# A change to a kernel

A Trainium2 kernel in raw Bass. Each change is traced through the code before it is run; then its result is given, and at the end why.

## The inputs

From the reference program:

~~~python
kernel_name = 'mk_xattn_ffn_d1_seqx_r2_35db0b'
~~~

The reference program's inputs, by name, type and shape:

~~~text
x: float32 [8, 1024, 512]
ctx_1024: float32 [8, 64, 512]
L0_xattn_ln_l_w: float32 [512]
L0_xattn_ln_l_b: float32 [512]
L0_xattn_ln_c_w: float32 [512]
L0_xattn_ln_c_b: float32 [512]
L0_xattn_Wq: float32 [512, 1024]
L0_xattn_Wkv: float32 [512, 2048]
L0_xattn_Wo: float32 [1024, 512]
L0_xattn_bo: float32 [512]
L0_ffn_clip_x: float32 [1]
L0_ffn_clip_down: float32 [1]
L0_ffn_w_gate: float32 [1408, 512]
L0_ffn_w_up: float32 [1408, 512]
L0_ffn_w_down: float32 [512, 1408]
~~~

## The kernel

This version passes the check below. Parts that the changes do not touch are left out, as marked.

~~~python
import numpy as np
import concourse.bass as bass
import concourse.mybir as mybir
from contextlib import ExitStack
fp32 = mybir.dt.float32
fp16 = mybir.dt.float16
bf16 = mybir.dt.bfloat16
i32 = mybir.dt.int32
ALU = mybir.AluOpType
ACT = mybir.ActivationFunctionType
AX = mybir.AxisListType
P = 128
# ... lines 13 to 17 left out
NG = NB * NTOK // GT
TT = GT // P
# ... lines 20 to 23 left out
FT = FF // P
# ... lines 25 to 42 left out
def rsqrt(nc, dve, y, v, t, sem, base, gain=1.0):
# ... lines 44 to 63 left out
        self.eng, self.sem, self.n = eng, sem, 0
# ... lines 65 to 70 left out
def attention(nc, ctx, sem, keep, vectors, ctx_in, wq, wkv, wo, x_in, w_gate, w_up, w_down, kv_d, fold_d, x1_d, gate_up_q, down_q):
    sb = lambda n, s, d: ctx.enter_context(nc.sbuf_tensor(n, s, d))
# ... lines 73 to 163 left out
    keep.done = dict(magic_set=magic_set, scores=scores, m_psum=m_psum, v_psum=v_psum, f_spilled=f_spilled, x1_stored=x1_stored, x1_seen=x1_seen)
# ... lines 165 to 189 left out
    def row_beside(s, t):
        if s + 1 == NG:
            return None
        return {6: 0, 7: 1}.get(t) if s == 1 else {3: 0, 4: 1, 6: 2, 7: 3}.get(t)
# ... lines 194 to 324 left out
    def on_gpsimd(pool):
# ... lines 326 to 331 left out
        def bias(g, t):
# ... lines 333 to 343 left out
        for t in range(TT):
            bias(0, t)
        for s in range(NG):
# ... lines 347 to 349 left out
            for t in range(1, KT):
                if s == 1:
                    if t == 1:
                        pool.wait_ge(prob_lo, 3)
                    elif t == 2:
                        pool.wait_ge(prob_lo, 5)
                    elif t == 3:
                        pool.wait_ge(y_lo, 4 * 2 + TT)
                add_up(s, t)
            if more:
                for t in range(TT):
                    bias(s + 1, t)
    def on_scalar(act):
# ... lines 363 to 375 left out
        def fold(s, u):
            if keys_folded_in(s) is not None:
                fold_key(keys_folded_in(s), u)
            elif values_folded_in(s) is not None:
                fold_value(values_folded_in(s), u)
        def cap(g, t):
# ... lines 382 to 389 left out
            nc.scalar.activation(E[:, g % 2, t], ring[t % 4][:], ACT.Relu, scale=keep.score_scale[:],
                                 bias=keep.score_bias[:, k:k + 1]).then_inc(capped, 1)
        def floor(g, t):
            act.wait_ge(capped, 8 * g + t + 1)
            nc.scalar.activation(E[:, g % 2, t], E[:, g % 2, t], ACT.Relu, scale=-1.0, bias=keep.bounds[:, 0:1]).then_inc(floored, 1)
        def exp(g, t):
            act.wait_ge(floored, 8 * g + t + 1)
            nc.scalar.activation(E[:, g % 2, t], E[:, g % 2, t], ACT.Exp, bias=keep.bounds[:, 1:2]).then_inc(exps, 1)
# ... lines 398 to 412 left out
        def scale_unit(u):
            act.wait_ge(f_known, u + 1)
            for k in range(2) if u < FT else range(1):
                part = slice(k * D, (k + 1) * D) if u < FT else slice(0, FF)
                nc.scalar.activation(raw[:, part], raw[:, part], ACT.Identity, scale=inv[:, k:k + 1], bias=magic[:, 0:1]).then_inc(f_scaled, 1)
# ... lines 418 to 436 left out
        def context_high(c):
# ... lines 438 to 440 left out
            nc.scalar.activation(cT[:, 0, c, :], ring[c][:], ACT.Identity, scale=ccol[:, 0, c:c + 1], bias=ccol[:, 1, c:c + 1]).then_inc(c_kept, 1)
        def context_full(c):
            act.wait_ge(c_turned, c + 1)
            nc.scalar.activation(cf[:, c], ring[c][:], ACT.Identity, scale=ccol[:, 0, c:c + 1], bias=ccol[:, 1, c:c + 1]).then_inc(c_kept, 1)
        def keep_q_rows():
            act.wait_ge(qb_ready, 1)
            for half, rows in ((1, pd), (0, misc)):
                nc.scalar.activation(q_bias_rows[:, half * 512:half * 512 + 512], rows[:], ACT.Copy).then_inc(q_rows_kept, 1)
# ... lines 449 to 455 left out
        nc.scalar.activation(warm[:], magic[:, 0:1], ACT.Identity)
# ... lines 457 to 566 left out
    def on_vector(dve):
# ... lines 568 to 585 left out
        def norm_rows(g, t):
            wait(dve, y_lo, 4 * g + t - 1)
            j = norm_slot(g)
            nc.vector.tensor_scalar(y[:, t % 2], x[:, g % 4, t], mv[:, j, t, 0:1], rs[:, j, t:t + 1], ALU.subtract, ALU.mult).then_inc(ln_y, 1)
        def low_y(g, t):
            dve.wait_ge(y_hi, 4 * g + t + 1)
            nc.vector.tensor_tensor(y16[:, t % 2, 1], y[:, t % 2], y16[:, t % 2, 0], ALU.subtract).then_inc(y_lo, 1)
        def fold_key(b, u):
            dve.wait_ge(m_hi, 8 * b + u + 1)
            nc.vector.scalar_tensor_tensor(M2[:, 1, u // 2, :, u % 2, :], ring[u % 4][:].rearrange("p (t u) -> p t u", t=KT),
                                           mcol[:, u // 2:u // 2 + 1], M2[:, 0, u // 2, :, u % 2, :], ALU.mult, ALU.subtract).then_inc(m_lo, 1)
        def fold_value(b, q):
            dve.wait_ge(v_hi, 8 * b + q + 1)
            nc.vector.scalar_tensor_tensor(stage[:, q // 2, 1, q % 2], value_product(b, q)[:], VALUE_GAIN, stage[:, q // 2, 0, q % 2],
                                           ALU.mult, ALU.subtract).then_inc(v_lo, 1)
        def fold(s, u):
            if keys_folded_in(s) is not None:
                fold_key(keys_folded_in(s), u)
            elif values_folded_in(s) is not None:
# ... lines 605 to 621 left out
        def low(g, t):
            dve.wait_ge(prob_hi, 8 * g + t + 1)
            nc.vector.tensor_tensor(probs(g, 1, t), E[:, g % 2, t], probs(g, 0, t), ALU.subtract).then_inc(prob_lo, 1)
        def take_sum(g, t):
# ... lines 626 to 628 left out
            xt, row = x[:, g % 4, t], keep.rows[:, TT * g + t]
            nc.vector.tensor_tensor_reduce(xt, po[t % 2][:], xt, keep.out_scale[:], -3e38,
                                           ALU.add, ALU.max, row[:, 2:3]).then_inc(outs_taken, 1)
        def take_stats(g, t):
            xt, row = x[:, g % 4, t], keep.rows[:, TT * g + t]
# ... lines 634 to 640 left out
            elif g == NG - 1:
# ... lines 642 to 659 left out
        def round_unit(u):
# ... lines 661 to 663 left out
            nc.vector.tensor_scalar(quant[:, 0:n], raw[:, 0:n], MAGIC, QMAX, ALU.subtract, ALU.min).then_inc(f_rounded, 1)
# ... lines 665 to 715 left out
        def weight_low(kind, c):
            k = (WK, WV)[kind]
            dve.wait_ge(w_hi, DC * kind + c + 1)
            nc.vector.scalar_tensor_tensor(w16[kind][:, 1, c], (wk32, wv32)[kind][:, c], sc[:, 0, k:k + 1], w16[kind][:, 0, c],
                                           ALU.mult, ALU.subtract).then_inc(w_lo, 1)
        def kv_low(kind, n):
            dve.wait_ge(kv_hi, IC * kind + n + 1)
            if kind == 0 and n < FIRST:
                nc.vector.scalar_tensor_tensor(half_of(kind, 1, n), pair_product(kind, n), sc[:, 0, WK:WK + 1], half_of(kind, 0, n),
                                               ALU.mult, ALU.subtract).then_inc(kv_lo, 1)
            else:
                nc.vector.tensor_tensor(half_of(kind, 1, n), pair_product(kind, n), half_of(kind, 0, n), ALU.subtract).then_inc(kv_lo, 1)
        def q_low(n):
            dve.wait_ge(q_hi, n + 1)
            nc.vector.scalar_tensor_tensor(keep.wqT16[:, 1, n, :], ring[n % 4][:], sc[:, 0, WQ:WQ + 1], keep.wqT16[:, 0, n, :],
                                           ALU.mult, ALU.subtract).then_inc(q_lo, 1)
        def wo_low(k):
            dve.wait_ge(o_hi, k + 1)
            nc.vector.scalar_tensor_tensor(keep.wo16[:, 1, 2 * k:2 * k + 2], wo32[:, 2 * k:2 * k + 2], sc[:, 0, WO:WO + 1],
                                           keep.wo16[:, 0, 2 * k:2 * k + 2], ALU.mult, ALU.subtract).then_inc(o_lo, 1)
# ... lines 736 to 770 left out
        def context_low(c):
# ... lines 772 to 774 left out
            nc.vector.tensor_tensor(cT[:, 1, c, :], cf[:, c], cT[:, 0, c, :], ALU.subtract).then_inc(c_lo, 1)
# ... lines 776 to 814 left out
        def context_centre():
            for t in range(TT):
                nc.vector.tensor_scalar(cx[:, t, :], cx[:, t, :], cmv[:, t, 0:1], cr[:, 0, t:t + 1], ALU.subtract, ALU.mult).then_inc(c_centred, 1)
        def split_q_bias():
# ... lines 819 to 821 left out
            for h in range(2):
                rows = slice(64 * h, 64 * h + 64)
                own = [q_parts_flat[rows, a].rearrange("p (j z s) -> p j z s", j=2, s=KS)[:, :, 0:16:5, :] for a in range(2)]
                spread = qb[rows, :].rearrange("p (j i s) -> p j i s", j=2, s=1).broadcast_to((64, 2, 4, KS))
                do(nc.vector.tensor_copy(own[0], spread))
                nc.vector.tensor_tensor(own[1], spread, own[0], ALU.subtract).then_inc(qb_split, 1)
# ... lines 828 to 1037 left out
        nc.vector.bn_aggr(keep.rows[:, TT * NG - 1, 0:2], st1[:, 0:2, :].rearrange("p k s -> p (k s)")).then_inc(x1_seen, 1)
        nc.vector.tensor_reduce(keep.ends[:, 3:4], xt, AX.X, ALU.min).then_inc(keep.row_known, 1)
    def on_tensor(pe):
        def ring_free(s, t):
            if s == 0:
                pe.wait_ge(m_lo, 4 + t + 1)
            elif keys_folded_in(s - 1) is not None:
                pe.wait_ge(m_lo, 8 * keys_folded_in(s - 1) + 4 + t + 1)
            elif s > 1 and values_folded_in(s - 1) is not None:
# ... lines 1047 to 1062 left out
        def fold_keys(b, c):
# ... lines 1064 to 1069 left out
            elif b == 0:
# ... lines 1071 to 1085 left out
        def fold_values(b, k):
# ... lines 1087 to 1096 left out
            elif k >= 2:
# ... lines 1098 to 1109 left out
        def fold(s, u):
# ... lines 1111 to 1114 left out
            elif values_folded_in(s) is not None:
# ... lines 1116 to 1175 left out
        def product(kind, n):
            if kind == 0 and n < 6:
                pe.wait_ge(kv_lo, n - 3)
            elif n >= 2:
# ... lines 1180 to 1189 left out
        def project_bias():
            pe.wait_ge(kv_lo, 4)
            for half, rows in enumerate((misc, pd)):
                for c in range(DC):
                    ins = nc.tensor.matmul(rows[32 * c:32 * c + 32, :], bias_cols[:, c, :], wq32[:, c, half * 512:half * 512 + 512],
# ... lines 1195 to 1204 left out
        def bias_product():
            pe.wait_ge(qb_split, 2)
            for i in range(4):
                for m, (a, b) in enumerate(SPLITS):
                    for h in range(2):
                        rows = slice(64 * h, 64 * h + 64)
                        for j in range(2):
                            n, col = 4 * j + i, 64 * h + 32 * j
                            ins = nc.tensor.matmul(misc[col:col + 32, :], q_parts_flat[rows, a, n * 32:(n + 1) * 32], kv16[0][rows, :, b, n, :],
# ... lines 1214 to 1261 left out
                bias_product()
        for s in range(NG):
            more = s + 1 < NG
            for t in range(KT):
                score(s, t)
                if s == 0 and t % 2 == 1:
                    fold_values(0, t // 2)
            for t in range(TT):
                if s > 0:
                    output(s - 1, t)
                    for u in FOLD_AFTER[t]:
                        fold(s, u)
        for t in range(TT):
            output(NG - 1, t)
    return on_sync, on_gpsimd, on_scalar, on_vector, on_tensor
def ffn(nc, ctx, sem, keep, gate_up_q, down_q, x1_d, h_d, out):
    sb = lambda n, s, d: ctx.enter_context(nc.sbuf_tensor(n, s, d))
    w = keep.w
    done = keep.done
    xa2 = sb("xa", [P, 2, TT, D], fp32)
    xq = sb("xq", [P, TT, D], fp16)
    xqT = sb("xqT", [P, 2, DC, GT], fp16)
    sg = sb("sg", [P, 4, GT], fp32)
    xa3 = sb("xa3", [P, 2, TT, D], fp32)
    gate_scale = sb("gate_scale", [P, FT], fp32)
    rowq, rtmp, rvar, far, one = keep.rowq, keep.rtmp, keep.rvar, keep.far, keep.one
    hscale = sb("hscale", [P, FT], fp32)
# ... lines 1289 to 1294 stand in the diff
    ones = sb("ones", [P, P], fp32)
    diag = sb("scale_diag", [P, DC, P], fp32)
    hb = sb("hb", [P, 5, FT, GT], fp32)
    LATE = 5
    SEQ_GROUPS = (0, 1, NG - 2, NG - 1)
    PAIRS = range(1, NG // 2 - 1)
    JOINT = tuple(range(1, FT, 2))
    NJ, NS = len(JOINT), FT - len(JOINT)
    ALL_J, ALL_S = NJ * len(PAIRS), NS * len(PAIRS)
    joint = lambda p, i: NJ * (p - 1) + i // 2
    PRODUCTS = ("first", "third", "second", "gate_a", "fourth", "up_a", "gate_b")
    TAKEN = ("seed", "third", "silu_a", "fourth", "silu_b")
    def count_to(order, what, K):
        before, j, k = K // NJ * NJ * len(order), K % NJ, order.index(what)
        if what == order[-1]:
            return before + (len(order) * (j + 1) + 2 if j + 1 < NJ else NJ * len(order))
        return before + (len(order) * j + k + (k >= 2) if j > 0 else k + 1)
    made_joint = lambda what, K: count_to(PRODUCTS, what, K)
    taken_joint = lambda what, K: count_to(TAKEN, what, K)
    single = lambda p, i: NS * (p - 1) + i // 2
    wide_w = w[:, 0:2].rearrange("p j n -> p (j n)")
    hid = lambda slot: wide_w.bitcast(fp32).rearrange("p (i n) -> p i n", n=GT) if slot == LATE else hb[:, slot]
    hid16 = lambda slot: (wide_w if slot == LATE else hb[:, slot].rearrange("p i n -> p (i n)").bitcast(fp16)).rearrange("p (i t u n) -> p i t u n", t=TT, u=2, n=P)[:, :, :, 0]
    by_tile = lambda block: block.rearrange("p (t n) -> p t n", n=P)
    by_tiles = lambda blocks: blocks.rearrange("p i (t n) -> p i t n", n=P)
    xa = [xa2[:, 0], xa2[:, 1], xa3[:, 0],
          xqT[:, :, :, :].rearrange("p j c n -> p (j c n)").bitcast(fp32).rearrange("p (t d) -> p t d", t=TT), xa3[:, 1]]
# ... lines 1322 to 1325 left out
    SUMS_T, SUMS_W = 2 * 4 * 2 * GT, 4 * 2 * len(JOINT) * P
    tsum = spare16[:, 0:SUMS_T].rearrange("p (z k c n) -> p z k c n", z=2, k=4, c=2)
    wsum = spare16[:, SUMS_T:SUMS_T + SUMS_W].rearrange("p (k c j n) -> p k c j n", k=4, c=2, j=len(JOINT))
    kept = spare_hb[:, 2 * FT * GT - 4 * GT:].rearrange("p (k n) -> p k n", k=4)
    r_kept_in, u_kept_in = lambda K: kept[:, K % 2], lambda K: kept[:, 2 + K % 2]
    spare_row = sb("spare_row", [P, D], fp32)
    spare_pair = xq[:, :, :].rearrange("p t d -> p (t d)").bitcast(fp32).rearrange("p (t d) -> p t d", t=2)
    ODD = 5
    r_slot = lambda q: ODD if q == ODD else (2 + q - (q > ODD)) % 5
    r_uses = lambda q: sum(1 for k in range(q) if r_slot(k) == r_slot(q))
    def r_tile(slot, t):
        if slot < ODD:
            return xa[slot][:, t]
        return spare_pair[:, t] if t < 2 else (keep.bo, spare_row)[t - 2][:]
    bank = [ctx.enter_context(nc.psum_tensor(f"bank{i}", [P, 512], fp32)) for i in range(8)]
    pg, pu = [bank[0], bank[5], bank[1], bank[2]], [bank[6], bank[7], bank[3], bank[4]]
    first_turned = bank[1:5]
    single_bank = (bank[6], bank[5], bank[7])
    joint_bank, seed_bank, third_bank, cross_bank = (bank[1], bank[0]), bank[3], bank[2], bank[4]
    BY_CHUNK = 2
    wg = w[:, 0].rearrange("p (c i) -> p c i", c=DC)
    wu = w[:, 1].rearrange("p (c i) -> p c i", c=DC)
    wd = w[:, 2].rearrange("p (t n) -> p t n", t=FT)
    gate_up_turned, down_turned = sem("gate_up_turned"), sem("down_turned")
    d_spread = sem("d_spread")
    step, range_in, range_all = sem("rows_step"), sem("range_in"), sem("range_all")
    a_loaded = [sem("a_loaded0"), sem("a_loaded1")]
    x_step, x_rounded = sem("x_step"), sem("x_rounded")
    x_turned = [sem("x_turned_even"), sem("x_turned_odd")]
    x_scaled0, x_turned0, x_kept0 = sem("x_scaled0"), sem("x_turned0"), sem("x_kept0")
    gates, ups, silus, hs, reaches, hmaxs = sem("gates"), sem("ups"), sem("silus"), sem("hs"), sem("reaches"), sem("hmaxs")
# ... lines 1357 to 1363 stand in the diff
    h_loaded, blocks_used = keep.arrived[0:6], sem("blocks_used")
    r_loaded = keep.arrived[6:12]
    out_stored = [sem(f"out_stored{k}") for k in range(6)]
    h_scaled, h_step, h_rounded = sem("h_scaled"), sem("h_step"), sem("h_rounded")
    downs, down_taken, added, added_too = sem("downs"), sem("down_taken"), sem("added_by_pool"), sem("added_by_dve")
    COL_HALVES = (slice(0, D // 2), slice(D // 2, D))
    og = out.rearrange("b (j p t) d -> (b j) p t d", j=2, p=P)
    HOME = [0, 1] * (NG // 2 - 3) + [0, 4, 0, 1, 2, 3]
    KEPT = NG - 5
    stores_of = lambda slot, g: sum(1 for k in range(min(g, KEPT)) if HOME[k] == slot)
    taken_as = lambda q: KEPT + q if q < 5 else q - 5
    h_slot = lambda q: LATE if q % 6 == LATE else HOME[KEPT + q % 6]
    h_loads = lambda q: IN_OPENING + 16 * len(THIRDS) * (q // 6 + (q % 6 == LATE))
    r_loads = lambda q: IN_OPENING + (48 if r_slot(q) == ODD else 16 * r_uses(q) + 16)
    h_stores = lambda slot, g: IN_OPENING + 16 * stores_of(slot, g)
    BY_SCALAR = (FT - 2, FT)
    scaled_by = lambda q, m: 1 + (FT * q + m if q < 2 else 2 * FT + (FT + 2) * (q - 2) + m)
    THIRDS = ((0, 4), (4, 8), (8, FT))
    parts = lambda q: (tuple((m, m + 1) for m in range(FT)), ((0, 2), (2, 4), (4, 6), (6, 8), (8, FT)), THIRDS)[min(q, 2)]
    rounded_to = lambda q, m: parts_before(q) + [m1 for m0, m1 in parts(q)].index(m) + 1
    BY_BLOCK = 12
    parts_before = lambda q: sum(len(parts(k)) for k in range(q)) + 1
    token_halves = (slice(0, GT // 2), slice(GT // 2, GT))
    sums_of = lambda q: pu if q % 2 == 0 else pg
    def wait(eng, s, v):
        if v > 0:
            eng.wait_ge(s, v)
    def fetch(sp):
# ... lines 1392 to 1397 left out
        for g in range(2):
            sp.dma_start(xa[g], x1_d[g]).then_inc(a_loaded[g], 16)
    do = [0]
    def reach(c, stats, far, spare):
        c(nc.vector.tensor_tensor(far, stats[:, :, 2], stats[:, :, 0], ALU.subtract))
        c(nc.vector.tensor_tensor(spare, stats[:, :, 0], stats[:, :, 3], ALU.subtract))
        c(nc.vector.tensor_tensor(far, far, spare, ALU.max))
    def range_of_rows(dve, count):
        c = Counter(dve, step)
        part = slice(0, count)
        stats = keep.rows[:, part]
        dve.wait_ge(done["x1_seen"], count // TT)
        c(nc.vector.tensor_scalar(rvar[:, part], stats[:, :, 1], EPS, None, ALU.add))
        rsqrt(nc, dve, rowq[:, part], rvar[:, part], rtmp[:, part], step, c.n)
        c.n += RSQRT_OPS
        reach(c, stats, far[:, part], rtmp[:, part])
        c(nc.vector.scalar_tensor_tensor(far[:, part], far[:, part], keep.clips[:, 0:1], rowq[:, part], ALU.mult, ALU.mult))
        c(nc.vector.tensor_reduce(keep.last_far[:, TT:TT + 1], far[:, part], AX.X, ALU.max))
        do[0] = c.n
    def normalise(dve):
        dve.wait_ge(a_loaded[0], 16)
        for t in range(TT):
            nc.vector.tensor_scalar(xa[0][:, t], xa[0][:, t], keep.rows[:, t:t + 1, 0], rowq[:, t:t + 1], ALU.subtract, ALU.mult).then_inc(x_step, 1)
    def reach_of_rows(dve):
# ... lines 1422 to 1425 left out
        reach(c, keep.rows[:, part], far[:, part], rtmp[:, part])
        do[0] = c.n
    keep.fetch, keep.range_of_rows, keep.normalise, keep.reach_of_rows = fetch, range_of_rows, normalise, reach_of_rows
    def on_sync(sp):
        def load_a(g):
            sp.wait_ge(x_rounded, g - 2) if g > 2 else sp.wait_ge(x_kept0, DC)
            sp.dma_start(xa[g % 2], x1_d[g]).then_inc(a_loaded[g % 2], 16)
        def turn_down_weights(c):
            if c == 0:
                sp.wait_ge(done["f_spilled"], 16 * UNITS)
            rows = slice(c * P, (c + 1) * P)
            sp.dma_start_transpose(wd[:, :, rows], down_q[rows]).then_inc(down_turned, 16)
        def turn(g):
# ... lines 1439 to 1441 left out
            elif g // 2 > 2:
# ... lines 1443 to 1462 left out
        def load_r(q):
# ... lines 1464 to 1469 left out
            else:
                sp.dma_start(xa[slot], x1_d[taken_as(q)]).then_inc(r_loaded[slot], 16)
# ... lines 1472 to 1485 left out
        for p in PAIRS:
            stored = [g for g in (2 * p, 2 * p + 1) if g < KEPT]
            turn(2 * p + 2)
            if p + 1 in PAIRS:
# ... lines 1490 to 1498 left out
            if p + 1 in PAIRS:
# ... lines 1500 to 1516 left out
        for q in range(NG):
# ... lines 1518 to 1520 left out
            if q < NG - 1:
                sp.wait_ge(added, 2 * q + 2)
                sp.wait_ge(added_too, 2 * q + 2)
                if slot == ODD:
                    sp.dma_start(og[taken_as(q)][:, 0:2], spare_pair).then_inc(out_stored[slot], 16)
                    for t in (2, 3):
                        sp.dma_start(og[taken_as(q)][:, t], r_tile(slot, t)).then_inc(out_stored[slot], 16)
                else:
                    sp.dma_start(og[taken_as(q)], xa[slot]).then_inc(out_stored[slot], 16)
            else:
                for t in range(TT - 1):
                    if t < 2:
                        sp.wait_ge(added, 2 * q + t + 1)
                    else:
                        sp.wait_ge(added_too, 2 * q + t - 1)
                    sp.dma_start(og[taken_as(q)][:, t], xa[slot][:, t]).then_inc(out_stored[slot], 16)
                for k, half in enumerate(COL_HALVES):
                    sp.wait_ge(added_too, 2 * q + TT - 2 + k)
                    sp.dma_start(og[taken_as(q)][:, TT - 1, half], xa[slot][:, TT - 1, half]).then_inc(out_stored[slot], 16)
            if 1 < q < ODD + 2:
                load_r(q + 4)
            if ODD + 2 < q < NG - 3:
                load_r(q + 3)
        for k in range(6):
            whole = 3 if k == ODD else sum(1 for q in range(NG - 1) if r_slot(q) == k)
            sp.wait_ge(out_stored[k], 16 * whole + (16 * (TT + 1) if k == r_slot(NG - 1) else 0))
    def on_gpsimd(pool):
        pool.wait_ge(done["magic_set"], 2)
        nc.gpsimd.partition_all_reduce(one[:, 10:11], magic[:, 0:1], P, bass.bass_isa.ReduceOp.max)
# ... lines 1550 to 1560 stand in the diff
            every = lambda half, c0: half[:, c0:c0 + 2, P:].rearrange("p c (j u n) -> p c j u n", u=2, n=P)[:, :, :, 0]
            nc.gpsimd.tensor_tensor(wsum[:, 2], every(wg, 0), every(wu, 0), ALU.subtract).then_inc(w_summed, 1)
            nc.gpsimd.tensor_tensor(wsum[:, 0], every(wu, 0), every(wu, 2), ALU.add).then_inc(w_summed, 1)
            pool.wait_ge(w_summed, 2)
            nc.gpsimd.tensor_tensor(wsum[:, 1], wsum[:, 0], every(wg, 0), ALU.subtract).then_inc(w_summed, 1)
            pool.wait_ge(w_summed, 3)
            nc.gpsimd.tensor_tensor(wsum[:, 3], every(wg, 2), wsum[:, 1], ALU.subtract).then_inc(w_summed, 1)
        def add_fourth(p, i):
            K = joint(p, i)
            pool.wait_ge(joints_taken, taken_joint("fourth", K))
            pool.wait_ge(joints_taken, taken_joint("third", K))
            nc.gpsimd.tensor_tensor(u_kept_in(K), u_kept_in(K), r_kept_in(K), ALU.add).then_inc(j_up_b, 1)
        def joint_hidden_b(p, i):
            K, g = joint(p, i), 2 * p + 1
            if HOME[g] < 2:
                pool.wait_ge(h_stored[HOME[g]][i // 4], h_stores(HOME[g], g))
            pool.wait_ge(joints_taken, taken_joint("silu_b", K))
# ... lines 1578 to 1606 stand in the diff
            pool.wait_ge(r_loaded[slot], r_loads(q))
            for t in range(2):
                pool.wait_ge(down_taken, 4 * q + t + 1)
                nc.gpsimd.tensor_tensor(r_tile(slot, t), r_tile(slot, t), sg[:, t], ALU.add).then_inc(added, 1)
    def on_scalar(act):
        def silu(n):
            act.wait_ge(gates, n + 1)
            if n == 2 * FT:
                act.wait_ge(j_hs_a, ALL_J)
            elif n == 2 * FT + 1:
                act.wait_ge(j_hs_b, ALL_J)
            elif n == 2 * FT + 2:
                act.wait_ge(single_hs, 2 * ALL_S - 1)
            elif n == 2 * FT + 3:
                act.wait_ge(single_hs, 2 * ALL_S)
# ... lines 1622 to 1627 stand in the diff
            if T == 0:
                act.wait_ge(hs, 2 * FT - 1 + b)
            else:
                act.wait_ge(single_hs, 2 * T - 1 + b)
            nc.scalar.activation(sg[:, b], single_bank[(4 * T + 2 * b) % 3][:], ACT.Silu, scale=gate_scale[:, i:i + 1]).then_inc(single_silus, 1)
        def seed(p, i):
            K = joint(p, i)
            if K == 0:
                act.wait_ge(hs, 2 * FT - 3)
            else:
                act.wait_ge(joints_taken, taken_joint("silu_a", K - 1))
            act.wait_ge(joints, made_joint("first", K))
            nc.scalar.activation(seed_bank[:], joint_bank[K % 2][:], ACT.Copy).then_inc(joints_taken, 1)
        def keep_third(p, i):
            K = joint(p, i)
            act.wait_ge(joints, made_joint("third", K))
            wait(act, j_crossed, K - 1)
            wait(act, j_up_b, K - 1)
            nc.scalar.activation(r_kept_in(K), third_bank[:], ACT.Copy).then_inc(joints_taken, 1)
        def joint_silu_a(p, i):
            K = joint(p, i)
            act.wait_ge(joints, made_joint("gate_a", K))
            if K == 0:
                act.wait_ge(hs, 2 * FT - 3)
            else:
                act.wait_ge(j_hs_a, K)
            nc.scalar.activation(sg[:, 2], seed_bank[:], ACT.Silu, scale=gate_scale[:, i:i + 1]).then_inc(joints_taken, 1)
        def joint_silu_b(p, i):
            K = joint(p, i)
            act.wait_ge(joints, made_joint("gate_b", K))
            if K == 0:
                act.wait_ge(hs, 2 * FT - 2)
            else:
                act.wait_ge(j_hs_b, K)
            nc.scalar.activation(sg[:, 3], joint_bank[K % 2][:], ACT.Silu, scale=gate_scale[:, i:i + 1]).then_inc(joints_taken, 1)
        def keep_fourth(p, i):
            K = joint(p, i)
            act.wait_ge(joints, made_joint("fourth", K))
            wait(act, j_hs_b, K - 1)
            nc.scalar.activation(u_kept_in(K), joint_bank[K % 2][:], ACT.Copy).then_inc(joints_taken, 1)
        nc.scalar.activation(one[:, 11:12], magic[:, 1:2], ACT.Silu)
        act.wait_ge(x_turned0, DC)
        act.wait_ge(scales_ready, 1)
# ... lines 1671 to 1678 stand in the diff
                seed(p, i)
                keep_third(p, i)
# ... lines 1681 to 1688 stand in the diff
        for n in range(2 * FT, 4 * FT):
            silu(n)
        act.wait_ge(scales_ready, 3)
        for q in range(NG):
            slot = h_slot(q)
            if q >= LATE:
                act.wait_ge(h_loaded[slot], h_loads(q))
            for m in range(FT):
                for part in token_halves if q == 0 and m == 0 else (slice(0, GT),):
                    nc.scalar.activation(hid(slot)[:, m, part], hid(slot)[:, m, part], ACT.Identity, scale=hscale[:, m:m + 1], bias=magic[:, 0:1]).then_inc(h_scaled, 1)
            if q > 1:
                act.wait_ge(h_scaled, scaled_by(q, FT))
                for m in range(*BY_SCALAR):
                    nc.scalar.activation(hid16(slot)[:, m], by_tile(hid(slot)[:, m]), ACT.Identity, bias=magic[:, 1:2]).then_inc(h_scaled, 1)
    def on_vector(dve):
        rows = keep.rows
        do_ = Counter(dve, step)
        do_.n = do[0]
        late = slice(NG * TT - TT, NG * TT)
        v, y, t4 = rvar[:, late], rowq[:, late], rtmp[:, late]
        def beside(ins):
            do_.n += 1
            ins.then_inc(step, 1)
            return do_.n
        dve.wait_ge(done["x1_seen"], NG)
        do_(nc.vector.tensor_scalar(v, rows[:, late, 1], EPS, None, ALU.add))
        seeded = beside(nc.vector.tensor_scalar(y.bitcast(i32), v.bitcast(i32), -0.5, float(0x5F3759DF), ALU.mult, ALU.add))
        dve.wait_ge(keep.row_known, TT)
        centred = beside(nc.vector.tensor_scalar(keep.ends[:], keep.ends[:], rows[:, NG * TT - 1, 0:1], None, ALU.subtract))
        dve.wait_ge(step, seeded)
        spread = beside(nc.vector.tensor_tensor(t4, v, y, ALU.mult))
        dve.wait_ge(step, centred)
        beside(nc.vector.tensor_reduce(far[:, NG * TT - 1:NG * TT], keep.ends[:], AX.X, ALU.max, apply_absolute_value=True))
        dve.wait_ge(step, spread)
        do_(nc.vector.tensor_tensor(t4, t4, y, ALU.mult))
        do_(nc.vector.scalar_tensor_tensor(t4, t4, -10.0 / 3.0, t4, ALU.add, ALU.mult))
        do_(nc.vector.scalar_tensor_tensor(y, t4, 5.0, y, ALU.add, ALU.mult))
        do_(nc.vector.tensor_tensor(t4, v, y, ALU.mult))
        do_(nc.vector.scalar_tensor_tensor(t4, t4, -0.5 * 0.375 ** 3, y, ALU.mult, ALU.mult))
        do_(nc.vector.scalar_tensor_tensor(y, t4, 1.5 * 0.375, y, ALU.add, ALU.mult))
        do_(nc.vector.scalar_tensor_tensor(keep.last_far[:, 0:TT], far[:, late], keep.clips[:, 0:1], y, ALU.mult, ALU.mult))
        nc.vector.tensor_reduce(one[:, 0:1], keep.last_far[:], AX.X, ALU.max).then_inc(range_in, 1)
        dve.wait_ge(range_all, 1)
        nc.vector.reciprocal(one[:, 3:4], one[:, 4:5]).then_inc(scales_ready, 1)
        dve.wait_ge(scales_ready, 1)
        for c in range(DC):
            if c == 0:
                dve.wait_ge(x_turned0, DC)
                do_(nc.vector.tensor_scalar(xa[0][:, c], first_turned[c][:], one[:, 3:4], MAGIC, ALU.mult, ALU.add))
            else:
                dve.wait_ge(x_scaled0, c)
            do_(nc.vector.tensor_scalar(xa[0][:, c], xa[0][:, c], MAGIC - QMAX - 1.0, MAGIC + QMAX, ALU.max, ALU.min))
# ... lines 1741 to 1746 stand in the diff
        def bound_x(g):
            dve.wait_ge(x_normed, TT * g)
            nc.vector.tensor_scalar(xa[g % 2], xa[g % 2], QMAX, -QMAX - 1.0, ALU.min, ALU.max).then_inc(x_step, 1)
        def round_x(g):
            dve.wait_ge(x_step, TT + g)
            if g > 1:
                dve.wait_ge(x_turned[(g - 1) % 2], 64 * (g // 2))
            nc.vector.tensor_scalar(xq[:], xa[g % 2], MAGIC, MAGIC, ALU.add, ALU.subtract).then_inc(x_rounded, 1)
        SUM_OF = (2, 0, 1, 3)
        def sum_x(p, k):
            a, b, to = turned(2 * p), turned(2 * p + 1), tsum[:, p % 2]
            if k == 0:
                dve.wait_ge(x_turned[0], 64 * p)
                dve.wait_ge(x_turned[1], 64 * (p + 1))
                nc.vector.tensor_tensor(to[:, 2], b[:, 2:4], b[:, 0:2], ALU.subtract).then_inc(x_summed, 1)
            if k == 1:
                nc.vector.tensor_tensor(to[:, 0], b[:, 0:2], a[:, 0:2], ALU.subtract).then_inc(x_summed, 1)
            if k == 2:
                dve.wait_ge(x_summed, 4 * (p - 1) + 2)
                nc.vector.tensor_tensor(to[:, 1], b[:, 2:4], to[:, 0], ALU.subtract).then_inc(x_summed, 1)
            if k == 3:
                dve.wait_ge(x_summed, 4 * (p - 1) + 3)
                nc.vector.tensor_tensor(to[:, 3], a[:, 2:4], to[:, 1], ALU.subtract).then_inc(x_summed, 1)
        def hidden(s, i):
            n, g = FT * s + i, SEQ_GROUPS[s]
            dve.wait_ge(silus, n + 1)
            dve.wait_ge(ups, n + 1)
            nc.vector.tensor_tensor(hb[:, HOME[g], i], pu[n % 4][:], sg[:, n % 4], ALU.mult).then_inc(hs, 1)
# ... lines 1775 to 1780 left out
        def single_hidden(p, i, b):
            T, g = single(p, i), 2 * p + b
            room(g, i)
            dve.wait_ge(single_silus, 2 * T + 1 + b)
            dve.wait_ge(singles, 4 * T + 2 + 2 * b)
            nc.vector.tensor_tensor(hb[:, HOME[g], i], single_bank[(4 * T + 2 * b + 1) % 3][:], sg[:, b], ALU.mult).then_inc(single_hs, 1)
# ... lines 1787 to 1790 left out
            dve.wait_ge(joints, made_joint("second", K))
            nc.vector.tensor_tensor(cross_bank[:], joint_bank[K % 2][:], r_kept_in(K), ALU.add).then_inc(j_crossed, 1)
        def joint_hidden_a(p, i):
            K, g = joint(p, i), 2 * p
            room(g, i)
            dve.wait_ge(joints_taken, taken_joint("silu_a", K))
            dve.wait_ge(joints, made_joint("up_a", K))
            nc.vector.tensor_tensor(hb[:, HOME[g], i], cross_bank[:], sg[:, 2], ALU.mult).then_inc(j_hs_a, 1)
        def pair_reach(p, i):
            if i % 2 == 0:
                dve.wait_ge(single_hs, 2 * single(p, i) + 2)
            else:
                dve.wait_ge(j_hs_a, joint(p, i) + 1)
                dve.wait_ge(j_hs_b, joint(p, i) + 1)
            step_ = HOME[2 * p + 1]
            nc.vector.tensor_reduce(hmax_p[:, p % 2, i:i + 1], hb[:, 0:step_ + 1:step_, i], AX.XY, ALU.max, apply_absolute_value=True).then_inc(pair_reaches, 1)
        def join_pair(p):
            dve.wait_ge(pair_reaches, FT * p)
            nc.vector.tensor_tensor(hmax[:], hmax[:], hmax_p[:, p % 2], ALU.max).then_inc(hmaxs, 1)
        for slot in range(4):
            dve.wait_ge(done["x1_stored"][slot], 16 * NG // 4)
        for c in range(DC):
            nc.vector.tensor_scalar(diag[:, c], keep.ident32[:], keep.down_scale[:, c:c + 1], None, ALU.mult).then_inc(ones_set, 1)
        def join_group(s):
            dve.wait_ge(reaches, FT * (s + 1))
            nc.vector.tensor_tensor(hmax[:], hmax[:], hmax_g[:, 0:FT], ALU.max).then_inc(hmaxs, 1)
        for i in range(FT):
# ... lines 1818 to 1843 stand in the diff
                if i in (1, 5):
                    bound_x(2 * p + 2 + i // 5)
                if i in (3, 7):
# ... lines 1847 to 1869 stand in the diff
                reach(2, i - 1)
            if i == 1:
                pair_reach(PAIRS[-1], JOINT[-1])
            if i == 2:
                join_pair(PAIRS[-1])
        reach(2, FT - 1)
        join_group(2)
        def last_hidden(part, k):
            n, i = 4 * FT - 1, FT - 1
            dve.wait_ge(silus, n + 1)
            dve.wait_ge(ups, n + 1 + k)
            nc.vector.tensor_tensor(hb[:, HOME[last], i, part], pu[(n + k) % 4][:, part], sg[:, n % 4, part], ALU.mult).then_inc(hs, 1)
        def last_reach(part, k):
            dve.wait_ge(hs, 4 * FT + k)
            nc.vector.tensor_reduce(hmax_g[:, FT - 1 + k:FT + k], hb[:, HOME[last], FT - 1, part], AX.X, ALU.max, apply_absolute_value=True).then_inc(reaches, 1)
        def join(col, i, to):
            dve.wait_ge(reaches, 3 * FT + col + 1)
            dve.wait_ge(hmaxs, joined + 1 + col)
            return nc.vector.scalar_tensor_tensor(to, hmax_g[:, col:col + 1], hscale[:, i:i + 1], one[:, 8:9], ALU.mult, ALU.max)
        last, joined = NG - 1, 3 + len(PAIRS)
        dve.wait_ge(hmaxs, joined)
        for i in range(FT - 1):
            hidden(3, i)
            if i == 0:
                do_(nc.vector.tensor_tensor(hmax[:], hmax[:], hscale[:], ALU.mult))
                nc.vector.tensor_reduce(one[:, 8:9], hmax[:], AX.X, ALU.max).then_inc(hmaxs, 1)
            if i == 1:
                do_(nc.vector.reciprocal(one[:, 9:10], keep.clips[:, 1:2]))
                do_(nc.vector.tensor_scalar(clip_scale[:], hscale[:], one[:, 9:10], None, ALU.mult))
# ... lines 1899 to 1908 left out
        do_(nc.vector.reciprocal(one[:, 7:8], one[:, 5:6]))
        nc.vector.tensor_scalar(hscale[:], clip_scale[:], one[:, 7:8], None, ALU.mult).then_inc(scales_ready, 1)
        do_(nc.vector.tensor_tensor(one[:, 6:7], one[:, 5:6], keep.clips[:, 1:2], ALU.mult))
        dve.wait_ge(d_spread, 1)
        do_(nc.vector.tensor_scalar(down[:], pg[0][:], one[:, 6:7], None, ALU.mult))
        def round_h(q, n):
# ... lines 1915 to 1919 left out
            nc.vector.tensor_scalar(ints[:, m0:last], by_tiles(hid(h_slot(q))[:, m0:last]), MAGIC, QMAX, ALU.subtract, ALU.min).then_inc(h_step, 1)
# ... lines 1921 to 1934 left out
        for k, part in enumerate(token_halves):
            dve.wait_ge(h_scaled, k + 1)
            nc.vector.tensor_scalar(hid16(h_slot(0))[:, 0, 2 * k:2 * k + 2], by_tile(hid(h_slot(0))[:, 0, part]), MAGIC, QMAX, ALU.subtract, ALU.min).then_inc(h_step, 1)
# ... lines 1938 to 1960 left out
        for k, half in enumerate(COL_HALVES):
# ... lines 1962 to 1964 left out
            nc.vector.tensor_tensor(xa[slot][:, tile, half], xa[slot][:, tile, half], sg[:, tile, half], ALU.add).then_inc(added_too, 1)
    def on_tensor(pe):
        halves = (slice(0, GT // 2), slice(GT // 2, GT))
        def up(s, i):
# ... lines 1969 to 1974 left out
            elif n == 2 * FT + 1:
                pe.wait_ge(joints_taken, taken_joint("third", ALL_J - 1))
            elif n == 2 * FT + 2:
                pe.wait_ge(joints_taken, taken_joint("silu_b", ALL_J - 1))
            elif n == 2 * FT + 3:
# ... lines 1980 to 1987 left out
            elif n == 2 * FT + 1:
                pe.wait_ge(j_hs_a, ALL_J)
            elif n == 2 * FT + 2:
                pe.wait_ge(single_hs, 2 * ALL_S - 1)
            elif n == 2 * FT + 3:
# ... lines 1993 to 2001 left out
        def single_product(p, i, w):
# ... lines 2003 to 2007 left out
            elif w == 0:
                pe.wait_ge(single_hs, 2 * T - 1)
            elif w == 1:
                pe.wait_ge(single_silus, 2 * T)
            elif w == 2:
# ... lines 2013 to 2026 left out
        def joint_begin(p, i):
# ... lines 2028 to 2033 left out
            pe.wait_ge(x_summed, 4 * (p - 1) + 1)
            if K == 0:
                pe.wait_ge(w_summed, 4)
# ... lines 2037 to 2040 left out
        def joint_middle(p, i):
            K = joint(p, i)
            pe.wait_ge(x_summed, 4 * (p - 1) + 3)
# ... lines 2044 to 2046 left out
        def joint_late(p, i):
            K = joint(p, i)
            pe.wait_ge(x_summed, 4 * (p - 1) + 4)
# ... lines 2050 to 2060 left out
        for c in range(DC):
            for t in range(TT):
                ins = nc.tensor.transpose(first_turned[c][:, t * P:(t + 1) * P], xa[0][:, t, c * P:(c + 1) * P], keep.ident32[:])
# ... lines 2064 to 2078 left out
        for p in PAIRS:
# ... lines 2080 to 2083 left out
            for i in JOINT:
# ... lines 2085 to 2094 left out
            joint_close(p, JOINT[-1])
# ... lines 2096 to 2100 left out
        pe.wait_ge(ones_set, 2 + DC)
# ... lines 2102 to 2141 left out
def program(nc, x, ctx_in, ln_l_w, ln_l_b, ln_c_w, ln_c_b, wq, wkv, wo, bo, clip_x, clip_down, w_gate, w_up, w_down, out):
    with ExitStack() as ctx:
        sb = lambda n, s, d: ctx.enter_context(nc.sbuf_tensor(n, s, d))
        keep = Kept()
        keep.ident32 = sb("ident32", [P, P], fp32)
        keep.own_row = sb("own_row", [P, KS], fp32)
        keep.bo = sb("bo", [P, D], fp32)
        keep.clips = sb("clips", [P, 2], fp32)
        keep.row_scale = sb("row_scale", [P, 2, FT], fp32)
        keep.score_bias = sb("score_bias", [P, NCTX // KS], fp32)
        keep.score_scale = sb("score_scale", [P, 1], fp32)
        keep.bounds = sb("score_bounds", [P, 2], fp32)
        keep.out_scale = sb("out_scale", [P, 1], fp32)
        keep.out_unscale = sb("out_unscale", [P, 1], fp32)
        keep.rows = sb("x1_rows", [P, NG * TT, 4], fp32)
        keep.down_scale = sb("down_scale", [P, DC], fp32)
        keep.magic = sb("magic", [P, 2], fp32)
        keep.rowq = sb("rowq", [P, NG * TT], fp32)
        keep.rtmp = sb("rtmp", [P, NG * TT], fp32)
        keep.rvar = sb("rvar", [P, NG * TT], fp32)
        keep.far = sb("far", [P, NG * TT], fp32)
        keep.one = sb("one", [P, 12], fp32)
        keep.ends = sb("last_row_ends", [P, 4], fp32)
        keep.last_far = sb("last_far", [P, TT + 1], fp32)
        keep.w = sb("w", [P, 3, FT * D], fp16)
        halves = keep.w[:, :, :].rearrange("p k n -> p (k n)")
        keep.wqT16 = halves[:, 0:2 * IC * D].rearrange("p (a c n) -> p a c n", a=2, c=IC)
        keep.wo16 = halves[:, 2 * IC * D:4 * IC * D].rearrange("p (a c n) -> p a c n", a=2, c=IC)
# ... lines 2170 to 2174 left out
        h_d = nc.dram_tensor("hidden", [NG, P, FT, GT], fp32).ap()
        with ExitStack() as signals:
            sem = lambda n: signals.enter_context(nc.semaphore(n))
# ... lines 2178 to 2226 left out
~~~

## The check

Each version is built for the chip and then run in the instruction-level simulator with its race detector on. The run must end, and the outputs must be finite and agree with the reference within bounds. A version can fail by a data race, a semaphore race, a deadlock, NaN or inf, wrong values, a read of memory that it has not written, or a refusal by the build. The simulator fills memory that was never written with NaN and refuses most reads of bytes that still belong to an earlier tile.

## Change 1, to the kernel above

~~~diff
--- before.py
+++ after.py
@@ -1289,6 +1289,7 @@
     hmax = sb("hmax", [P, FT], fp32)
     hmax_g = sb("hmax_g", [P, FT + 1], fp32)
     hmax_p = sb("hmax_p", [P, 2, FT], fp32)
+    row_bias = sb("row_bias", [P, NG * TT], fp32)
     clip_scale = sb("clip_scale", [P, FT], fp32)
     down = sb("down", [P, D], fp32)
     magic = keep.magic
@@ -1357,7 +1358,7 @@
     IN_OPENING = 16
     h_stored = [keep.arrived[12:15], keep.arrived[15:18]]
     singles, single_silus, single_hs = sem("single_products"), sem("single_silus"), sem("single_hs")
-    w_summed, x_normed, x_summed = sem("weights_summed"), sem("x_normed_by_pool"), sem("x_summed")
+    w_summed, x_normed, x_summed = sem("weights_summed"), sem("x_normed"), sem("x_summed")
     joints, joints_taken = sem("joint_products"), sem("joints_taken_by_scalar")
     j_crossed, j_hs_a, j_up_b, j_hs_b, pair_reaches = sem("j_crossed"), sem("j_hs_a"), sem("j_up_b"), sem("j_hs_b"), sem("pair_reaches")
     scales_ready, ones_set = sem("scales_ready"), sem("ones_set")
@@ -1550,11 +1551,6 @@
         def over_partitions(k):
             pool.wait_ge(range_in, k + 1)
             nc.gpsimd.partition_all_reduce(one[:, 4 + k:5 + k], one[:, k:k + 1], P, bass.bass_isa.ReduceOp.max).then_inc(range_all, 1)
-        def normalise_row(g, t):
-            j, k = g % 2, 4 * g + t
-            if t == 0:
-                pool.wait_ge(a_loaded[j], 16 * (g // 2) + 16)
-            nc.gpsimd.tensor_scalar(xa[j][:, t], xa[j][:, t], keep.rows[:, k:k + 1, 0], rowq[:, k:k + 1], ALU.subtract, ALU.mult).then_inc(x_normed, 1)
         def sum_weights():
             pool.wait_ge(ones_set, 2 + DC)
             pool.wait_ge(gate_up_turned, 32)
@@ -1578,29 +1574,11 @@
             pool.wait_ge(j_up_b, K + 1)
             nc.gpsimd.tensor_tensor(hb[:, HOME[g], i], u_kept_in(K), sg[:, 3], ALU.mult).then_inc(j_hs_b, 1)
         over_partitions(0)
-        pool.wait_ge(ones_set, 1)
-        for t in range(TT):
-            normalise_row(1, t)
-        for t in range(TT):
-            normalise_row(2, t)
         sum_weights()
-        for g in (3, 4):
-            for t in range(TT):
-                normalise_row(g, t)
         for p in PAIRS:
             for i in JOINT:
-                rows = {1: (2 * p + 3, 0), 3: (2 * p + 3, 2), 7: (2 * p + 4, 0), 9: (2 * p + 4, 2)}.get(i)
-                g, t = rows if rows and rows[0] < NG else (None, None)
-                if i > 1:
-                    add_fourth(p, i - 2)
-                if g:
-                    normalise_row(g, t)
-                if i > 1:
-                    joint_hidden_b(p, i - 2)
-                if g:
-                    normalise_row(g, t + 1)
-            add_fourth(p, JOINT[-1])
-            joint_hidden_b(p, JOINT[-1])
+                add_fourth(p, i)
+                joint_hidden_b(p, i)
         over_partitions(1)
         for q in range(NG):
             slot = r_slot(q)
@@ -1622,6 +1600,11 @@
             else:
                 wait(act, hs, n - 3)
             nc.scalar.activation(sg[:, n % 4], pg[n % 4][:], ACT.Silu, scale=gate_scale[:, n % FT:n % FT + 1]).then_inc(silus, 1)
+        def normalise_row(g, t):
+            j, k = g % 2, 4 * g + t
+            if t == 0:
+                act.wait_ge(a_loaded[j], 16 * (g // 2) + 16)
+            nc.scalar.activation(xa[j][:, t], xa[j][:, t], ACT.Identity, scale=rowq[:, k:k + 1], bias=row_bias[:, k:k + 1]).then_inc(x_normed, 1)
         def single_silu(p, i, b):
             T = single(p, i)
             act.wait_ge(singles, 4 * T + 2 * b + 1)
@@ -1671,8 +1654,19 @@
         for c in range(1, DC):
             nc.scalar.activation(xa[0][:, c], first_turned[c][:], ACT.Identity, scale=one[:, 3:4], bias=magic[:, 0:1]).then_inc(x_scaled0, 1)
         act.wait_ge(scales_ready, 2)
+        act.wait_ge(ones_set, 1)
+        normalise_row(1, 0)
+        normalise_row(1, 1)
         for n in range(2 * FT):
             silu(n)
+            if n in (0, 1):
+                normalise_row(1, n + 2)
+            if n in (3, 4, 5, 6):
+                normalise_row(2, n - 3)
+            if n in (9, 10, 11, 12):
+                normalise_row(3, n - 9)
+            if n in (15, 16, 17, 18):
+                normalise_row(4, n - 15)
         for p in PAIRS:
             single_silu(p, 0, 0)
             for i in JOINT:
@@ -1681,8 +1675,13 @@
                 single_silu(p, i - 1, 1)
                 if i > 1:
                     joint_silu_b(p, i - 2)
+                g, t = {1: (2 * p + 3, 0), 3: (2 * p + 3, 2), 7: (2 * p + 4, 0), 9: (2 * p + 4, 2)}.get(i, (NG, 0))
+                if g < NG:
+                    normalise_row(g, t)
                 joint_silu_a(p, i)
                 single_silu(p, i + 1, 0)
+                if g < NG:
+                    normalise_row(g, t + 1)
                 keep_fourth(p, i)
             single_silu(p, FT - 1, 1)
             joint_silu_b(p, JOINT[-1])
@@ -1741,6 +1740,7 @@
             nc.vector.tensor_scalar(xqT[:, 0, c], xa[0][:, c], MAGIC, None, ALU.subtract).then_inc(x_kept0, 1)
         nc.vector.tensor_scalar(gate_scale[:], keep.row_scale[:, 0, :], one[:, 4:5], None, ALU.mult).then_inc(scales_ready, 1)
         do_(nc.vector.tensor_scalar(rowq[:], rowq[:], one[:, 3:4], None, ALU.mult))
+        do_(nc.vector.scalar_tensor_tensor(row_bias[:], rows[:, :, 0], -1.0, rowq[:], ALU.mult, ALU.mult))
         nc.vector.memset(hmax[:], 0.0).then_inc(ones_set, 1)
         nc.vector.memset(ones[:], 1.0).then_inc(ones_set, 1)
         do_(nc.vector.tensor_scalar(hscale[:], keep.row_scale[:, 1, :], one[:, 4:5], None, ALU.mult))
@@ -1818,26 +1818,30 @@
             hidden(0, i)
             if i > 0:
                 reach(0, i - 1)
-            if i in (1, 4):
-                bound_x(1 + i // 4)
             if i in (2, 7):
-                round_x(1 + i // 7)
+                bound_x(1 + i // 7)
+            if i in (3, 8):
+                round_x(1 + i // 8)
         reach(0, FT - 1)
         join_group(0)
         for i in range(FT):
             hidden(1, i)
             if i > 0:
                 reach(1, i - 1)
-            if i == 1:
+            if i == 2:
                 bound_x(3)
-            if i == 2:
+            if i == 3:
                 round_x(3)
-            if i in (7, 8, 9, 10):
-                sum_x(1, i - 7)
+            if i > 7:
+                sum_x(1, i - 8)
+            if i == FT - 1:
+                sum_x(1, 3)
         reach(1, FT - 1)
         join_group(1)
         for p in PAIRS:
             single_hidden(p, 0, 0)
+            if p - 1 in PAIRS:
+                pair_reach(p - 1, 7)
             for i in JOINT:
                 if i > 1:
                     joint_hidden_a(p, i - 2)
@@ -1847,23 +1851,28 @@
                     round_x(2 * p + 2 + i // 7)
                 single_hidden(p, i - 1, 1)
                 cross(p, i)
-                pair_reach(p, i - 1)
-                if i > 1:
-                    pair_reach(p, i - 2)
-                elif p - 1 in PAIRS:
-                    pair_reach(p - 1, JOINT[-1])
-                if i == 3 and p - 1 in PAIRS:
-                    join_pair(p - 1)
+                if i < 9:
+                    if i == 1 and p - 1 in PAIRS:
+                        pair_reach(p - 1, 10)
+                        pair_reach(p - 1, 9)
+                        join_pair(p - 1)
+                    pair_reach(p, i - 1)
+                    if i > 1:
+                        pair_reach(p, i - 2)
+                elif p + 1 in PAIRS:
+                    sum_x(p + 1, 0)
+                    sum_x(p + 1, 1)
                 single_hidden(p, i + 1, 0)
-            joint_hidden_a(p, JOINT[-1])
-            if p + 1 in PAIRS:
-                sum_x(p + 1, 0)
-                sum_x(p + 1, 1)
-            single_hidden(p, FT - 1, 1)
+            joint_hidden_a(p, 9)
+            pair_reach(p, 8)
+            single_hidden(p, 10, 1)
             if p + 1 in PAIRS:
                 sum_x(p + 1, 2)
                 sum_x(p + 1, 3)
-            pair_reach(p, FT - 1)
+        for i in range(FT):
+            if i == 1:
+                pair_reach(PAIRS[-1], 7)
+                pair_reach(PAIRS[-1], 10)
         for i in range(FT):
             hidden(2, i)
             if i > 0:
~~~

### Trace

1. Hunks in order.
 - `row_bias` [P, NG*TT] fp32 is added in SBUF, between `hmax_p` and `clip_scale`.
 - `x_normed` gets a new name string only.
 - Pool loses `normalise_row`, its `pool.wait_ge(ones_set, 1)` and the interleaving of `add_fourth`/`joint_hidden_b`.
 - Scalar gains `normalise_row` (reads `rowq`, `row_bias`; writes `xa[j]`; increments `x_normed`), a wait on `ones_set`, calls inside the silu loop, and calls inside the pair loop.
 - Vector gains one write of `row_bias`.
 - Vector's `bound_x`, `round_x`, `sum_x`, `pair_reach`, `join_pair` move. An extra `range(FT)` loop with two `pair_reach` calls is added.

2. Constants. `JOINT[-1]` is replaced by 9 and `FT - 1` by 10, so FT = 11, JOINT = 1,3,5,7,9, NJ = 5, NS = 6. TT = 4 (`spare_pair` plus two rows), and DC = 4 from the 32-row slices of `misc`.

3. Is `row_bias` legal and space-safe? It is 4*NG*TT bytes a partition, 256 for NG = 16. With D = GT = 512 the large tiles are hb 112640, w 33792, xa and xa3 32768, xqT and sg 16384, xq 4096, diag, down, bo and spare_row 8192, ident and ones 1024: 208896. Small tiles with a printable size come to about 2.7 KB, giving roughly 211.6 KB, plus 256, against about 208 KiB from the Trainium skill's SBUF page. The sum is near the limit, but NG, KS and the left-out tiles are not printed, so it cannot be closed to the byte. It leaves about 1 KB on these figures.

4. Who writes `row_bias` before its first read? `do_(...rowq[:]...)`, then `do_(...scalar_tensor_tensor(row_bias[:], rows[:, :, 0], -1.0, rowq[:], ...))`, then `memset(hmax[:]).then_inc(ones_set, 1)`. The body of `Counter` is left out, but `tensor_reduce(one[:, 0:1], keep.last_far[:] ...)` directly follows a `do_` that writes `last_far`, so `do_` waits for completion. Scalar has `act.wait_ge(ones_set, 1)` before the first row. All columns of `rows` are covered by `dve.wait_ge(done["x1_seen"], NG)`. Closed. Operands are SBUF fp32, and the bias and scale are [P, 1] pointers, legal for ACTIVATE.

5. Values. The old row is (x - m) * r; the new one is x*r + (-m*r). The Trainium skill says the affine is one fused multiply-add. The only new rounding is that of m*r, a relative 2^-24 step, so an integer rounds differently only at near-ties. `bound_x` still clips to QMAX and -QMAX-1. The joint sums and differences are built from the rounded values, so both paths see the same integers. Closed.

6. Opening counts. Rows (1,0), (1,1) precede silu 0; (1,2), (1,3) follow silus 0 and 1. Vector's `bound_x(1)` is now after `hidden(0, 2)`, needing x_normed 4: already issued by Scalar before silu 2. `round_x(1)` waits x_step TT + 1 = 5, then x_rounded = 1.
 Rows of group 2 follow silus 3..6; `bound_x(2)` at i = 7 needs 8: met. `round_x(2)` at i = 8. Group 3 rows follow n = 9..12; `bound_x(3)` after `hidden(1, 2)` (n = 13) needs 12: met. Group 4 rows follow n = 15..18.

7. Can Scalar block on a load that needs a later silu? `load_a(2)` waits x_kept0 DC, done before scales_ready 2. `load_a(3)` waits x_rounded 1, from Vector i = 3, needing silu 3; Scalar blocks only after silu 9. `load_a(4)` waits x_rounded 2, from i = 8, silu 8; Scalar blocks after silu 15. Even if sync puts `turn(1)`, `turn(2)`, `turn(3)` ahead of loads 2, 3, 4, the rounds needed are at n = 3, 8, 14, each a silu already issued. The sync order itself is left out; a store of the last blocks of group 1 before `load_a(4)` would block, and nothing printed shows one.

8. Pair loop on Scalar. At i = 1 it needs load 2p+3, which needs x_rounded 2p+1, from `round_x` at i = 7 of pair p-1 (p = 1: `round_x(3)` in the opening). At i = 7 it needs load 2p+4, which needs x_rounded 2p+2, from Vector i = 3. Vector at i = 3 needs only silus of steps up to 3. Suspicion: does sync place load 2p+3 behind `turn(2 * p + 2)`? That turn needs the round at Vector i = 3, whose `joint_hidden_a(p, 1)` needs a Scalar `joint_silu_a(p, 1)` behind the blocked row: a cycle. Pool could formerly have tolerated that order. The load lines are left out; load 2p+3 becomes ready with `turn(2p + 1)`, one pair earlier. Nothing printed shows the bad order.

9. `bound_x` in the pairs: at i = 1 it takes 2p+2, normalised at i = 7, 9 of pair p-1 (rows 0,1 and 2,3); at i = 5 it takes 2p+3, normalised at i = 1, 3. Both precede on Scalar without needing the blocked Vector instruction: rows 3 follow `single_silu(p, i + 1, 0)`, whose product banks free through earlier hiddens. The wait x_normed TT*g counts one in-order producer. Closed.

10. Pool order. Old: add_fourth(i-2), hidden_b(i-2) in sequence, with the last pair of calls after the loop. New: the same sequence without rows. The removed `ones_set >= 1` is implied by `ones_set >= 2 + DC` in `sum_weights`. Closed.

11. `pair_reach` counts per pair: i = 1,3,5,7 give 0,2,4,6 and 1,3,5; then 8; then 7, 10, 9 in the next pair: 4 + 3 + 1 + 3 = 11 = FT. `join_pair(p - 1)` waits FT*(p-1), before any reach of pair p. For the last pair the odd loop acts once (7 and 10), then the kept lines run 9 at i = 1 and `join_pair` at i = 2. The total is FT*len(PAIRS). Closed.

12. Does a late reach read an overwritten slot? Vector's rewrites of hb blocks 7, 9, 10 in pair p come after `join_pair(p - 1)` at i = 1, which waits pair_reaches FT*(p-1) and so for the reaches of p-1. Pool's `joint_hidden_b(p, 7)` needs silu_b of that K; Scalar's earlier `joint_silu_a` waits `j_hs_a >= K`, from a `joint_hidden_a` issued after `pair_reach(p-1, 9)`. Block 9 likewise. After the last pair `hidden(2, i)` writes HOME 2, while the reaches read 0 and 1. Closed.

13. Do the moved reaches wait for something behind them? `pair_reach(p-1, 7)` after `single_hidden(p, 0, 0)` needs j_hs_b of 7: Scalar's silu_b(7) is at i = 9 of p-1. `pair_reach(p-1, 9)` needs silu_b(9), issued at the end of pair p-1 on Scalar; its product is made by `joint_close`. No cycle.

14. `sum_x(p+1, 0)` now runs after `cross(p, 9)`. It waits for turn 2p+3, rounded at i = 7. `tsum` slot (p+1) % 2 was last read by PE in pair p-1, and `cross(p, 9)` waited a pair-p product, later on an in-order PE. If sync stores blocks 4..7 first, these need j_hs_b(7), whose silu needs nothing behind Vector's wait. k = 2 and 3 keep their x_summed waits. In the opening, i = 8, 9, 10 give k = 0, 1, 2 and then k = 3. Closed.

15. Weighing. No printed line gives a fault. The riskiest new access is Scalar's read of `row_bias`, closed by `act.wait_ge(ones_set, 1)`. What remains is a deadlock through the left-out sync order (steps 7, 8) and the near-full SBUF (step 3). The forecast is a pass, with deadlock the main alternative.

Verdict before the run: it passes the check (chance of passing: 77 in 100).

### Result

The version passed the check.

## Why change 1 passed

A near version failed with a data race:

~~~text
PsumBankConflict: PSUM bank conflict (core 0): DVE READ(bank3) and the earlier PE WRITE(bank3) both use PSUM bank 3, partitions 0-31, and nothing orders them: the earlier instruction is PE instruction #6659 and engine DVE is only synchronized with PE instructions through #6643.
Prior Instruction I-16760 :  PE Matmult out=[dt.float32@bank3_set:[[512, 128], [1, 512]]] in=[dt.float16@xa3_set+3584:[[8192, 128], [1, 512]], dt.float16@w_set+9984:[[16896, 128], [1, 128]]] start_tensor_calc=False stop_tensor_calc=True tile_size=(128, 128) tile_position=(0, 0)  update:S[ups]++1
[cut]
~~~

From that version to this one:

~~~diff
--- before.py
+++ after.py
@@ -1874,5 +1874,4 @@
                 pair_reach(PAIRS[-1], 7)
                 pair_reach(PAIRS[-1], 10)
-            hidden(2, i)
         for i in range(FT):
             hidden(2, i)
~~~

The near version broke the change where two of the last pair's reaches move into an added loop ahead of group NG-2's hidden products. The added loop acts only at `if i == 1:`, with two `pair_reach` calls, and the kept loop alone calls `hidden(2, i)`, once per i.

The near version also had `hidden(2, i)` in the added loop, so the series ran twice. On the second pass `dve.wait_ge(ups, n + 1)` repeats values already reached (23 to 33), so it orders nothing against newer products.

The message's PE write updates `ups` in bank3, which is `pu[2]`. Its weight offset 9984 = 5632 + 3·1408 + 128 means the up weights, c = 3, i = 1. With n % 4 = 2 that gives n = 34, the second product of the last group. The first pass had synchronized DVE with PE through `ups` 33. The DVE reader is not named; likely it is the repeated `hidden(2, 0)`, n = 22, also bank3. The first pass's `hs` increments had likely already let PE reuse the bank (PE's wait is left out).

The rule is in the message and the PSUM skill page: two engines on one bank and quadrant must be ordered. One `hidden` per product keeps that here.

On a chip. No chip run of this version is shown, and a pass in the simulator leaves that open.

The trace in hindsight. The forecast was right. Step 11 decided most: it counted 4 + 3 + 1 + 3 = 11 reaches per pair and saw that the added loop "acts once"; step 12 placed `hidden(2, i)` after the last pair. Neither checked that each hidden product is consumed once, the point the near version breaks.



Steps 3, 7, 8 and 14 rested on left-out lines or guesses: NG = 16, the unseen tiles, the sync queue's load and store order. The pass settles that the build finds room for `row_bias` and that the order of the loads makes no cycle in the simulator.

To carry over. When work is moved into an added copy of a loop, check that each consuming call still runs once per product: a repeated wait on an old semaphore count is already met and does not protect a PSUM bank that the producer reuses.
